# A change to a kernel

A Trainium2 kernel in raw Bass. Each change is traced through the code before it is run; then its result is given, and at the end why.

## The inputs

From the reference program:

~~~python
kernel_name = 'mk_seq_preln_d2_jaxref_r8_92dc67'
~~~

The reference program's inputs, by name, type and shape:

~~~text
L0_attn_x: float32 [8, 512, 128]
L0_attn_wq: float32 [128, 128]
L0_attn_wk: float32 [32, 128]
L0_attn_wv: float32 [32, 128]
L0_attn_wo: float32 [128, 128]
L0_ffn_router_w: float32 [128, 8]
L0_ffn_router_b: float32 [8]
L0_ffn_w1: float32 [8, 128, 1024]
L0_ffn_w2: float32 [8, 512, 128]
L1_attn_W_q: float32 [128, 128]
L1_attn_W_dkv: float32 [128, 32]
L1_attn_W_uk: float32 [32, 128]
L1_attn_W_uv: float32 [32, 128]
L1_attn_W_o: float32 [128, 128]
L1_attn_ln_gamma: float32 [32]
L1_attn_ln_beta: float32 [32]
L1_ffn_gate_w: float32 [8, 128]
L1_ffn_gate_b: float32 [8]
L1_ffn_w1: float32 [8, 128, 512]
L1_ffn_b1: float32 [8, 512]
L1_ffn_w2: float32 [8, 512, 128]
L1_ffn_b2: float32 [8, 128]
~~~

## The kernel

This version passes the check below. Parts that the changes do not touch are left out, as marked.

~~~python
import concourse.bass as bass
from concourse import mybir
from contextlib import ExitStack
from dataclasses import dataclass, field
F32 = mybir.dt.float32
BF16 = mybir.dt.bfloat16
I32 = mybir.dt.int32
ALU = mybir.AluOpType
ACT = mybir.ActivationFunctionType
AX = mybir.AxisListType.X
P = 128
BATCHES, SEQ, DIM = 8, 512, 128
QT = SEQ // P
TILES = BATCHES * QT
HEADS, HD = 16, 8
HALF_HEADS = HEADS // 2
KV0 = 4
LATENT = 32
EXPERTS = 8
FFN = 512
FCH = FFN // P
GB = 4
GT = GB * QT
TOPK = (1, 2)
GROUPS_OF = ((range(0, 4), range(4, 8)), (range(0, 4), range(4, 6), range(6, 7), range(7, 8)))
ALL_GROUPS = tuple((layer, g) for layer in range(2) for g in range(len(GROUPS_OF[layer])))
def half_of(layer, g):
    return GROUPS_OF[layer][g][0] // GB
def of_half(layer, half):
    return [g for g in range(len(GROUPS_OF[layer])) if half_of(layer, g) == half]
def streams(layer, g):
    return len(of_half(layer, half_of(layer, g))) > 1
def is_final(layer, g):
    return g == of_half(layer, half_of(layer, g))[-1]
def slots_done(layer, g):
    tiles = QT * TOPK[layer] * (GROUPS_OF[layer][g][-1] + 1 - half_of(layer, g) * GB)
    return tiles + (EXPERTS - 1) * (1 if is_final(layer, g) else -1)
def slots_in(layer, g):
    same = of_half(layer, half_of(layer, g))
    return slots_done(layer, g) - (slots_done(layer, g - 1) if g > same[0] else 0)
def slots_of_half(layer, half):
    return sum(slots_in(layer, g) for g in of_half(layer, half))
def first_slot(layer, g):
    return sum(slots_in(layer, k) for k in of_half(layer, half_of(layer, g)) if k < g)
SLOTS = tuple(tuple(slots_in(layer, g) for g in range(len(GROUPS_OF[layer]))) for layer in range(2))
MAXSLOTS = max(max(ns) for ns in SLOTS)
HALVES = BATCHES // GB
EPS = 1e-5
SCALE = float(HD) ** -0.5
NEG = -3.0e38
VW = HD + 1
CW = 32
VSTEP = 2 * VW
VROW = VW + HEADS * VSTEP + CW - VSTEP
GROUPS = 6
RUNS_OF_Q = ((0, 3, 0, 0), (3, 2, 1, 0), (5, 1, 2, 0))
RUNS_OF_K = ((5, 1, 0, 0), (3, 2, 0, 1), (0, 3, 0, 1))
PAIRS = HEADS // 2
HALF_PAIRS = PAIRS // 2
ROWS = GROUPS * HD
MASKROWS = ROWS + QT
MAXROWS = MASKROWS + 3
STACKS = 2
UNITS = (((0, 0, 0),), ((1, 0, 0),),
         ((0, 1, 0), (0, 3, 384)), ((1, 1, 0), (1, 3, 384)),
         ((0, 2, 0), (1, 2, 256)))
MASKS = {1: (2, SEQ, (0,)), 3: (2, SEQ, (0, 384)), 4: (1, 256, (0,))}
MASKS_A_QUAD = 4
C_ID, C_FIRST, C_ONE, C_RANK, C_THR, C_SLOT, C_HALF = 0, 128, 256, 264, 272, 288, 328
C_TOKEN = 332
C_EPS, C_MINUS, C_REGION = C_TOKEN + GT, C_TOKEN + GT + QT, C_TOKEN + GT + 2 * QT
C_ALL = C_REGION + EXPERTS
M_UP, M_LOW, M_MASK, M_TRI, MASK_COLS = 0, 128, 256, 320, 448
PAIR_OF_ONES = 1.0 + 0x3F80 / 2.0 ** 23
PAIR_OF_NEG = -(1.0 + 0x61FF61 / 2.0 ** 23) * 2.0 ** 127
BEHIND = 2
EXPD = 10
MAX_UNITS = sum(-(-HALF_PAIRS // (QT // (t + 1))) for t in range(QT))
FILL_SLOTS = 8
REST_LOADS = 15
W1_COLS = (2 * FFN, FFN + FCH + DIM)
W1_RING = (4, 6)
OUT_GROUP = 2
KEPT = 32
ON_THE_WAY = 2
TAKE_BEHIND = 14
APART = 5
DMA = 16
ROW = DIM + 1
RETURNED = 2 * GT * P
REGION = GB * SEQ + P
REGION_TILES = REGION // P
SPARE = EXPERTS - 1
def fills_of(layer):
    return [(g, first) for g, ns in enumerate(SLOTS[layer]) if is_final(layer, g)
            for first in range(0, EXPERTS - 1 if streams(layer, g) else ns, FILL_SLOTS)]
def group_of(layer, b):
    return [g for g, batches in enumerate(GROUPS_OF[layer]) if b in batches][0]
def is_last(layer, b):
    return b == GROUPS_OF[layer][group_of(layer, b)][-1]
def rooms(layer, g):
    return [b % GB for b in GROUPS_OF[layer][g]]
def batch_at(layer, g, x):
    return GROUPS_OF[layer][g][0] // GB * GB + x
def first_tile(layer, g):
    return QT * rooms(layer, g)[0]
def last_row(layer, x):
    return QT * x + QT - 1, TOPK[layer] - 1
# ... lines 109 to 126 left out
def heads_a_bank(t):
    return SEQ // ((t + 1) * P)
LETTERS = {
    "load_rest": "a", "stats": "b", "norm": "c", "turn": "d", "q0": "e", "kv0": "f", "mid": "g", "park": "h", "stacks": "i", "max": "j",
    "load_x": "k", "m_hi": "l", "m_mid": "m", "m_park": "n", "m_load": "o", "score": "p", "load_expert": "q", "values": "r", "fill": "s",
    "normalise": "t", "turn_ctx": "u", "project": "v", "logits": "w", "route": "x", "choose": "y", "places": "z", "scatter": "A",
    "fetch": "B", "turn_rows": "C", "fetch_w1": "D", "first": "E", "second": "F", "combine": "G", "lat": "H", "rotate": "I", "sum": "J",
    "hi": "K", "lat_turn": "L", "v1": "M", "rotate_k": "N", "mark": "O", "send": "P", "tail": "Q", "take_back": "R", "add": "S",
    "store": "T", "load_x 2": "U", "load_x 3": "V", "load_x 4": "W", "load_x 5": "X", "load_x 6": "Y", "load_x 7": "Z", "mark 0": "0",
    "mark 1": "1", "mark 2": "2", "mark 3": "3", "scatter 0": "4", "scatter 1": "5", "scatter 2": "6", "scatter 3": "7", "send 0": "8",
    "send 1": "9", "send 2": "+", "send 3": "-", "add 0": "*", "add 1": "/", "add 2": "=", "add 3": "<", "store 0": ">", "store 1": "!",
    "store 2": "?", "store 3": ".", "stats xn": ",", "stats lat": ":", "stats half": ";", "norm xn": "@", "norm lat": "#", "norm half": "%",
    "turn xn": "&", "turn half": "^",
}
ORDERS = {
    "pe": (
        "&ef&efjjjjjjjjjjjjjljjjjjjjjppppppjjlj&jjpepprjjjfpjjrppjrjpjljjrpj&jpjtjrpjprjjpejpjpjrjjprjpjltpjppjjujfpjvpjplrpjprpp&rjpjejjrp"
        "jptjp^pjpwjprjjprppjlrjjprjpjtjfpjju&pjvpepjjrpprpjprjlpprjpjrjtpjrpjp^jpjpjrjpjrpjpwjptpljjupjfjpvpjp&rjprjjprp^jpjrjpjltjpjwpjpr"
        "ppprjjrrjptplupppvpejjpjfj^jjpwpprrpprzppprppjjp&pjpjtjjjrjlrjejjrjrjjfptjjpupjpjpjlpjvpjjrjpprprjjjCrCEEEEpFtpFECFEFEFFEEEFFEFCEF"
        "pEFFppECEpFEFjEFEFpCFEEFlEFFE^EpFpFjjFpjrjjrjjprjjprjpptwpjupjlprpjvpjr&jjHpjIjrpjIjpprpjtppjLj^pplNMjrjjrjpwjpjrjjprpj&ptpjHupppv"
        "lppIIjjjrjrLjjp^jjpwppjrjjprpjpMlppNrprpjtjrjrjjtjju&vHjpIjpIjp^pwlppprpzppjrrjprpjLpjjpp&jjtpjpjpjjpMpjjlrjHjjrjjrjjNjrppptpppuIv"
        "ppjCCEEEEFFEEFFECFEEFFCELFEFjEFFEjEFCElEFFIjEFpCEFNEFjjFEEFFjjEEFFjjFjrpjrppplrjpjjprjpj^jMptppwjjrpjrjjr&jpjlrpHjppIjptjjpIpu&pjj"
        "rjprpjpvprpjjLprjNppHjlptprpjMpjjIjjrjrjrj^ppltIjjjL&jwHjjpupjjjppppjMpjNpjvjlpprrjrjrjjjIpIpj^jptpwjprjpprp&jjrjprpljLpjjMjtpjNpu"
        "pIjpvpjprpjrjpjrlpjrjjHppj^jpjIjppwtprpLpprpjNzprpprpjprrpjljptjpjujjrjjjrpjpjpjljjpvjpMjpjrjjprpjprpjptpjpjlpprpjpjptpjjrjjujrjpj"
        "vjprpjplrjpj^tjpwpjjrjpj^pjpwjjprppplrrpptpzpupprprpprprppCptpvEpEprprFrErFtFCECEEuEFvFE^FEFFCwEFE^EwFFzFEFEEEFCFEFzCEECEFEFFEFFCF"
        "EEEFEFFEEFCFFEECFEFEEFEFFEFEFCCEFEEFEFFECFEFEFEFCFEEEFEFEFFECFEFEFCFEEEFFEEFEFFECFEFCFEEEFFCEFEFEFCEEFEFEFFCEFEFEFEEFFEFEFEFF"),
    "act": (
        "@degf@gdefgglmppppp@lpdmpeppfggpppp@lprdmpppppep@prplpppmgupfppglppppdmp%erpppdppppplpmpgrp@fpudpgppepppplpprmp%ppppdp@pgrpppplmup"
        "fpppdp%ppdpgrplpmppppprpplupppmpep%gfd@pxpgpppppppprpppdlmergppupfpplpppppmCgErEECpFEFCEFEFEFEpFEFFEECFEFpEpFEpFFEpCEFEFFEF%EpCElF"
        "mFEEdFEpFFpFppprpppuplppm@pdHp%p#pprpKppgLlpmdpKMgpp@prpdppHupplpmpp#%KLpdpppgprppMplpppmrK@ugdpHp%dpplxmKppppp#pg@ppLprppppdppMlm"
        "pHrppppKupgpCppEEC#EFEFFEFECE%FEFFCEELFEFFEFEECElFFFEEKFpgEFCmEFFEEFFEKEFgFFpplpppmprpdMpppp@dlpmprHppp@ppup#pdKppppgLp@rpplKHpmgp"
        "pMp%r#dlppmLdKHppgppppupMp@Kl#gpmp%rppdpKpppppdpgrplLppmMpuppKpgppppl%mrHppdp#ppKxpppLgppppprKppgplmppuppplrmppppMpppppplppprmpppu"
        "p%ppplrmpdpp%pdpppplxpmprpppuppppppprpCppppEppEEr%CEuCEEEdEE%ExdCEEEEExCEECCEEEEEECEEEEECEEEECEEEECEEECEEEECEEECEEEEECECEEEEEEECEC"
        "EEEECEEEECEEEECEEEEEESS"),
    "dve": (
        ",,efefjjjjjjjjjjjjljjjjjjjj,jjjjlj,jejjjfjj,jjjjljjjjjtjjjjjjjjejjljtjjjjvfjlj;,jjjjjtjejjwjjjljjjjjtfjjjvjj;ejjl,jjjjtjjjjjjjwjtj"
        "ljjjvf;jjjjjjjjljjwtjjjjt,lv;jjejjjjwxfyzjjjjjtjljjjjjejjjtjjjfjjjvjjljjjj;EEEtEEEEEEEEEEEEEEjEEElEEEjjjjjjjjjGjGtGjGw,ljjvG;jjj:j"
        "IjjGGGIjjtjj,lGNjjjjjjwjjjtGj:Gvl;IIjjjjjjjjGGjjjwj,GGNGljtjjjtjjjv;jIjI:,jwxlyzjjjjjjjjjjjtjljjjjjjjjjNt:vIjEE;EEEEEEEEEjEjEElEEI"
        "jEENEjjEEjEjEjjjjljjjGGjjjGGt,jjGwjGjjGjGlj,j:jtjIIjGGjjjGGjv,jjjNjlGGGt;j:jjGjIjjjj,ltIjjjjjjwjjj:jjNjvj;ljjjjjIIjjtjwjjjjjljjjtj"
        "Njvj;jIjjjljj:jjjIjwxtyjNzjjljtjjjjjjjjjjljjjvjjjjjjtj00j;0ljjtjjjjjjjjv;jljjjtwjjjj0jwjjxlytzBBvtB;FFtF1BFvF;FFFw1xFywFFFzBFxFyFB"
        "FzBBFFF2FBFFBFFFFF3FFFBFFBFFFFBFFFFBFFFFBFFFFFBFFFFFBFFFBFFFBFFBFFFBFFFFFFFFFFFF*F*******//==<<"),
    "pool": (
        "bbggggmbpppmpbggppppmpbppppmppggppbppmpppppbmgppppgpppbpmppbppgmppppbppgppmpppppbmbpppppgpgppp44p44p4m44444444444ppppppmggbpppmppp"
        "GGGGpGpGpbmGGpbGbppcJppKpgbmJpKgppGGGpGpbpmbJcGpppKpGGgpppJppmbKgbpJbbmpppKpcpg55p55p55p55p55m55pp5555JpKgpppbbcJKgmJpKgpGGpGGppGm"
        "GGpbGGppGGmGbpppbJGGcpKppbgGGJpKmgpppppbbcbJpKmpgppbpJpKgbmpJpppcppKpgmpJppKgppbpmbpJcKppgpppJppKp44m44p4p44g44p4mp4p44p44pp4444mp"
        "ppp4pb44p44bp4m44pp4ppp44m44ppppppp55pppbpp55558855558b5888858855888558866666666777787777888888888888888888888888999999999++++++++"
        "----------------------SS"),
    "sp": (
        "aaaaaaaaaaaaaaahhiihhiinUoVWnXohhqinosiqssnohhssniqosZinhqoYhinqoiqnohhnoiiqnoqhhiDnDoiDDBBnBoDDBDDFBDDDDFFDDDBFDFDDFDDFDDFDnhFhFo"
        "FFissinossnhohsiinoshnohiinoDDDDnoBBBhDDBDhDFDDiFDDBDFDBDFDiDFDFDDDhnDDoFFFFFFhinoinohnhoiiqqqqqnohqqqhnioinhohnioihDDnoDhDDnioino"
        "nonoBBDBDBDDDDDDDDDDBDDBDBDDBDBDDDDBDQDDDDDDBDBDDDDDDBDDBDDDDBDDDDDBDDDDDDBDDBDDDBDDDBDDDBDDDDDDDRDDRRRRRRR>>>>!!?."),
}
BANKS = (
    "6767670240240240240624024024020204207260426027042604240240260420642074620420472404204202467024024607246024670240264026402407427024"
    "7026402420740242074620476207462047204204620420647204027402402402407246072460274260426702420460240246702462046240240274670246072402"
    "6074207427046204204207042064207462604204627042702402470264026402402477024026726476074670426706747206724062470742607267407627647027"
    "4620742604204240204760274072642704720742704274020274026472064627402460240240462704672046720674206472047240720420424076240724062402"
    "6407676247046247067420647204200472042074260420420472407647024024024207420676420670420674267067426760764720674206727467602746072470"
    "2640762402760472604204720420402706472064270420642064620470264206476042704240624026402406274706247042740240724676024760762406204204"
    "0247024026074260402470624702647206420472042072640270642046274062406240427402470246024702467260742042704024062072470247204204204207"
    "4206407204602404204270420742042047204620742047204207402764072046204720472042407247062740724024062746024627476767260676764767662667"
    "6760647672676066476767620676476762760646762767607472767606646762607467672776704672676076767426767076746267670664627670676")
ENGINES = {
    "load_rest": "sp", "load_x": "sp", "fill": "sp", "load_expert": "sp", "stats": "dve pool", "norm": "act", "turn": "pe act",
    "q0": "pe act dve", "kv0": "pe act dve", "lat": "pe act", "lat_turn": "pe act", "v1": "pe act", "rotate": "pe dve", "rotate_k": "pe dve",
    "sum": "pool", "hi": "act pool", "mid": "act pool", "park": "sp", "stacks": "sp", "max": "pe dve", "m_hi": "pe act dve", "m_mid": "act pool",
    "m_park": "sp", "m_load": "sp", "score": "pe act", "values": "pe", "normalise": "pe dve", "turn_ctx": "pe act", "project": "pe dve",
    "logits": "pe dve", "route": "dve act", "choose": "dve", "places": "pe dve", "scatter": "pool", "mark": "dve", "fetch_w1": "sp",
    "fetch": "sp", "turn_rows": "pe act", "first": "pe act", "second": "pe", "send": "pool", "combine": "pool dve", "take_back": "sp",
    "add": "dve", "store": "sp", "tail": "sp"}
SORTED = {"stats": "dve", "norm": "act", "turn": "pe", "mark": "dve", "scatter": "pool", "load_x": "sp", "send": "pool", "add": "dve",
          "store": "sp"}
RING_OF = {kind: "misc" for kind in ("turn", "q0", "kv0", "lat", "rotate", "lat_turn", "v1", "m_hi", "normalise", "values", "turn_ctx",
                                     "project", "logits", "places", "turn_rows", "second")}
RING_OF.update({kind: "pairs" for kind in ("max", "score", "first", "rotate_k")})
XT_KINDS = ("turn", "turn_ctx")
INDIRECT = ("scatter", "combine", "send")
MOST_IN_A_ROW = 2
LOADED = 4
def slot_before(layer, g, x, n):
    slots = [(layer, j, k) for j in range(len(SLOTS[layer])) for k in range(SLOTS[layer][j])]
    k = slots.index((layer, g, x)) - n
    return slots[k] if k >= 0 else None
def apart(s):
    return s.kind == "add" and batch_at(1, s.b, s.x) == APART
def variant(s):
    return s.kind + " " + str(s.x if s.kind in ("stats", "norm", "turn", "load_x") else s.b)
def takes_part(s, engine):
    on = ENGINES[s.kind].split()
    if s.kind == "norm" and s.x == "lat":
        on += ["pool"]
    if s.kind == "score" and s.y in MASKS:
        on += ["pool"]
    if s.kind == "values" and s.y and s.x % 2:
        on += ["act"]
    if s.kind == "first" and s.layer == 0:
        on += ["dve"]
    if s.kind == "fetch" and s.layer:
        on += ["dve"]
    if s.kind == "second":
        on += ["dve"] if s.layer else ["act"]
        if s.layer == 0 and (s.x % OUT_GROUP == OUT_GROUP - 1 or s.x == SLOTS[0][s.b] - 1):
            on += ["sp"]
    if s.kind == "add" and apart(s):
        on = ["act", "pool"]
    return engine in on
def all_steps():
    out = []
    def put(kind, layer=0, b=0, x=None, y=None):
        out.append(Step(kind, layer, b, x, y))
    for b in range(2, BATCHES):
        put("load_x", x=b)
    for n in range(REST_LOADS):
        put("load_rest", x=n)
    for layer in range(2):
        for n in range(len(fills_of(layer))):
            put("fill", layer, x=n)
        for e in range(EXPERTS):
            put("load_expert", layer, e)
        for b in range(BATCHES):
            for x in ("xn", "lat", "half") if layer else ("xn", "half"):
                for kind in ("stats", "norm", "turn") if x != "lat" else ("stats", "norm"):
                    put(kind, layer, b, x)
            for kind in ("lat", "lat_turn", "v1", "rotate_k") if layer else ("q0", "kv0"):
# ... lines 251 to 254 left out
            for f in range(2):
# ... lines 256 to 258 left out
                for t in range(QT):
                    for p0 in range(0, HALF_PAIRS, heads_a_bank(t)):
                        put("max", layer, b, f, (t, p0))
                for kind in ("m_hi", "m_mid", "m_park", "m_load"):
                    put(kind, layer, b, f)
# ... lines 264 to 272 left out
        for g in range(len(SLOTS[layer])):
            for kind in ("route", "choose", "places"):
                put(kind, layer, g)
            if streams(layer, g) and is_final(layer, g):
                put("tail", layer, g)
            for k in range(TOPK[layer]):
# ... lines 279 to 283 left out
            for j in range(SLOTS[layer][g]):
                for kind in ("fetch_w1", "first", "second", "send") if layer else ("fetch_w1", "first", "second"):
                    put(kind, layer, g, j)
            for q in range((SLOTS[layer][g] + 3) // 4):
# ... lines 288 to 299 left out
class Plan:
# ... lines 301 to 303 left out
        self.orders = {engine: [] for engine in ORDERS}
# ... lines 305 to 314 left out
    def rings_by_number(self):
        turn_of = {}
        for s in self.steps:
            name, size = {"score": ("expd", EXPD), "fetch": ("fetch", 2), "turn_rows": ("turn_rows", 2), "first": ("first", 2),
                          "second": ("kept", KEPT) if s.layer else ("out", 3), "fetch_w1": (f"w1{s.layer}", W1_RING[s.layer]), "combine": ("gathered", 4)
                          }.get(s.kind, (None, 1))
            if name and (s.kind != "second" or s.layer or s.x % OUT_GROUP == 0):
                k = turn_of.get(name, 0)
                s.slot, s.turn = k % size, k // size
                turn_of[name] = k + 1
    def users_of_xt(self, s):
        if s.kind == "turn_ctx":
            return [self.of("project", s.layer, s.b)]
        if s.x == "half":
            return [self.of("logits", s.layer, s.b)]
        if s.layer == 0:
            return [self.of("q0", 0, s.b), self.of("kv0", 0, s.b)]
        return [self.of("lat", 1, s.b), self.of("rotate", 1, s.b, "q", 1)]
    def group_before(self, layer, b):
        k = ALL_GROUPS.index((layer, group_of(layer, b)))
        return next(((j, g) for j, g in reversed(ALL_GROUPS[:k]) if b % GB in rooms(j, g)), None)
    def last_combine(self, layer, g):
        return self.of("combine", layer, g, rooms(layer, g)[-1], last_row(layer, rooms(layer, g)[-1]))
    def last_first(self, s):
        return self.of("first", s.layer, s.b, min(4 * s.x + 3, SLOTS[s.layer][s.b] - 1))
    def read_orders(self):
        number = dict.fromkeys(SORTED, 0)
        for engine, letters in ORDERS.items():
            queues = {}
            for s in self.steps:
                if (s.kind not in SORTED or apart(s)) and takes_part(s, engine):
                    queues.setdefault(LETTERS[s.kind], []).append(s)
                elif SORTED.get(s.kind) == engine and takes_part(s, engine):
# ... lines 348 to 368 left out
    def take_banks(self):
        banks = iter(BANKS)
        for s in self.orders["pe"]:
            if s.kind not in RING_OF or (s.kind == "values" and (s.y or s.x % 2)):
                continue
            if s.kind == "first" and s.layer and s.x % 2:
# ... lines 375 to 381 left out
    def fill_banks(self):
        self.read_out, self.told, self.inside = [0] * 8, [0] * 8, [None] * 8
        for s in self.orders["pe"]:
            if s.kind == "values" and (s.y or s.x % 2):
                s.uses = self.of("values", s.layer, s.b, s.x - s.x % 2, 0).uses
            else:
                s.uses = [self.fill(bank, s.kind != "values", banks) for bank, banks in s.uses]
    def fill(self, bank, told, banks):
        self.read_out[bank] += 1
        self.told[bank] += told
        use = Use(bank, [], self.read_out[bank], self.told[bank])
        for i in range(bank, bank + banks):
            if self.inside[i] and (self.inside[i].bank, self.inside[i].after) not in use.needs:
                use.needs.append((self.inside[i].bank, self.inside[i].after))
            self.inside[i] = use
        return use
    def order(self, engine):
        return self.orders[engine]
    def of(self, kind, layer=0, b=0, x=None, y=None):
        return self.place[kind, layer, b, x, y]
    def numbered(self, kind):
        return sorted((s for s in self.steps if s.kind == kind), key=lambda s: s.n)
def two_layers(nc, d):
    with ExitStack() as ctx:
        def sb(name, shape, dt=F32):
            return ctx.enter_context(nc.sbuf_tensor(name, shape, dt))
        def sem(name):
            return ctx.enter_context(nc.semaphore(name))
        def sems(name, n):
            return [sem(f"{name}{i}") for i in range(n)]
        plan = Plan()
        of = plan.of
        X = sb("X", [P, TILES, DIM])
# ... lines 415 to 429 left out
        router_b = sb("router_b", [P, 2, EXPERTS])
        w2 = [sb(f"w2_{layer}", [P, EXPERTS, FFN]) for layer in range(2)]
        tanh_a = w2[1][:, 0, :]
        rows_out = [w2[1][:, 1 + i, 0:OUT_GROUP * P] for i in range(3)]
        gathered = [w2[1][:, 4, i * DIM:(i + 1) * DIM] for i in range(4)]
        kept = [w2[0][:, i // QT, i % QT * DIM:(i % QT + 1) * DIM] for i in range(KEPT)]
        w1_space = sb("w1_now", [P, W1_RING[0] * W1_COLS[0]])
        w1_now = [[w1_space[:, i * W1_COLS[layer]:(i + 1) * W1_COLS[layer]] for i in range(W1_RING[layer])] for layer in range(2)]
        q_stack = [sb(f"q_stack{i}", [P, PAIRS, SEQ], BF16) for i in range(STACKS)]
        k_stack = [sb(f"k_stack{i}", [P, PAIRS, SEQ], BF16) for i in range(STACKS)]
# ... lines 440 to 443 left out
        rows_t = [sb(f"rows_t{i}", [P, SEQ])[:, :] for i in range(2)]
        hidden_t = [sb(f"hidden_t{i}", [P, SEQ])[:, :] for i in range(2)]
        xn_half = sb("xn_half", [P, GT, ROW])
        xn = sb("xn", [P, QT, DIM])
# ... lines 448 to 463 left out
        R = [route_space[:, i, :].rearrange("p (t e) -> p t e", t=GT) for i in range(6)]
# ... lines 465 to 480 left out
        psum = ctx.enter_context(nc.psum_tensor("psum", [P, 8, SEQ], F32))
        bank = [psum[:, i, :] for i in range(8)]
        def values_of(i, heads):
            return values[i][:, :, VW:VW + heads * VSTEP].rearrange("p t (h w) -> p t h w", w=VSTEP)
        def dram(name, shape, dt=F32):
            return nc.dram_tensor(name, shape, dt, kind="Internal").ap()
# ... lines 487 to 496 left out
        full, read = sems("bank_full", 8), sems("bank_read", 8)
        values_made = sem("values_made")
        constants_made = sem("constants_made")
        settled, var_made, rest_made = sem("settled"), sem("var_made"), sem("rest_made")
        route_begun, chosen_made, placed, experts_known = (sem(n) for n in ("route_begun", "chosen_made", "placed", "experts_known"))
        combined, places_known, marked, added = (sem(n) for n in ("combined", "places_known", "marked", "added"))
        hi_made, mid_made, values_in = sem("hi_made"), sem("mid_made"), sem("values_in")
        max_hi, max_mid, tanh_made = sem("max_hi"), sem("max_mid"), sem("tanh_made")
        route_exp, normed = sem("route_exp"), sem("normed")
        values_set, zeroed, lat_made = sem("values_set"), sem("zeroed"), sem("lat_made")
        rs_made, stats_made, paused = sem("rs_made"), sem("stats_made"), sem("paused")
        lat_scaled, lo_made, summed, max_lo, masked = sem("lat_scaled"), sem("lo_made"), sem("summed"), sem("max_lo"), sem("masked")
        rows_set = sems("rows_set", STACKS)
        x_loaded = sems("x_loaded", BATCHES)
        consts_loaded, attention_loaded, rest_loaded = sem("consts_loaded"), sem("attention_loaded"), sem("rest_loaded")
        w2_loaded, filled = sems("w2_loaded", 2), sems("filled", 2)
        w1_fetched = [sems(f"w1_fetched{layer}", W1_RING[layer]) for layer in range(2)]
        parked = {(n, i): sem(f"{n}_parked{i}") for n in "qk" for i in range(STACKS)}
        stacked = {(n, i, f): sem(f"{n}_stacked{i}{f}") for n in "qkm" for i in range(STACKS) for f in range(2)}
        max_parked = sems("max_parked", 2)
        back_loaded = sems("back_loaded", BATCHES)
        scattered, gathered_in = sems("scattered", GB), sems("gathered_in", 4)
        sent_back = sems("sent_back", KEPT)
        weighed, added_apart = sem("weighed"), sem("added_apart")
        fetched, stored, out_stored = sems("fetched", 2), sems("stored", 3), sem("out_stored")
        tails_set = sem("tails_set")
        REST_LOADED = REST_LOADS * DMA
        W2_LOADED = EXPERTS * DMA
        FILLED = [len(fills_of(layer)) * DMA for layer in range(2)]
        def batch_of(s):
            return s.layer * BATCHES + s.b
        def stack_of(s):
            return batch_of(s) % STACKS
        def stack_turn(s):
            return batch_of(s) // STACKS + 1
        def split_of(s):
            return {"q0": "q", "kv0": "k"}.get(s.kind, s.x)
        def parks_done(s):
            done = 0
            for k in range(stack_of(s), batch_of(s) + 1, STACKS):
                done += DMA * 3
            return done
        def stacks_done(name, k):
            return sum(4 * DMA if name == "k" and j < BATCHES else 2 * DMA for j in range(k % STACKS, k + 1, STACKS))
        def scores_of_earlier(s):
            k = batch_of(s) - STACKS
            quad = 3 if s.layer == 1 and k < BATCHES else 2 * s.x + 1
            return of("score", k // BATCHES, k % BATCHES, quad, len(UNITS) - 1)
        xt_users = plan.users["xt"]
        max_parks = plan.numbered("m_park")
        turns, firsts, seconds = (plan.numbered(kind) for kind in ("turn_rows", "first", "second"))
        def values_ready(layer, b):
            if layer == 0:
                return values_in, b + 1
            u = of("v1", 1, b).uses[0]
            return read[u.bank], u.after
        def values_used(layer, b):
            k = layer * BATCHES + b - 3
            return of("values", k // BATCHES, k % BATCHES, 3, 1).n // 2 + 1 if k >= 0 else 0
        def kv_of(layer, h):
            return h // (HEADS // KV0) if layer == 0 else h
        def k_of(layer, pair):
            return pair // (PAIRS // KV0) if layer == 0 else pair
        def rows_of_group(layer, g, q):
            return min(4, SLOTS[layer][g] - 4 * q)
        def rows_sent(layer, g, x):
            return sum(DMA * QT * TOPK[j] for j, k in ALL_GROUPS[:ALL_GROUPS.index((layer, g)) + 1] if x in rooms(j, k))
        def marks_sent(g, x):
            return rows_sent(1, g, x) - DMA * QT
        def gathers_made(g, x):
            return of("combine", 0, g, x, last_row(0, x)).n + 1
        def stores_before(head):
            out = 0
            for s in plan.numbered("second"):
                if s.x % OUT_GROUP == 0 and s.layer == 0 and s.slot == head.slot and s.turn < head.turn:
                    out += DMA
            return out
        def stores_made(g):
            out = [0, 0, 0]
            for s in plan.numbered("second"):
                if s.x % OUT_GROUP == 0 and s.layer == 0 and s.b <= g:
                    out[s.slot] += DMA
            return out
        def sends_made(g):
            out = [0] * KEPT
            for s in plan.numbered("second"):
                if s.layer == 1 and s.b <= g:
                    out[s.slot] += DMA
            return out
        def rows_landed(s):
            out = 0
            for k in plan.numbered("fetch"):
                if k.slot == s.slot and k.n <= s.n:
                    out += DMA * (rows_of_group(k.layer, k.b, k.x) if streams(k.layer, k.b) else 1)
            return out
        def places_read(s):
            return sum((SLOTS[1][g] + 3) // 4 for g in range(s.b)) + s.x + 1
        def adds_made(s):
            return sum(not apart(k) and k.n <= s.n for k in plan.numbered("add"))
        def taken_back(b, k):
            first = (2 * b + k) * SEQ
            return scratch[:, first:first + SEQ].rearrange("p (t d) -> p t d", t=QT)
        def tiles_of(layer, g):
            return slice(first_tile(layer, g), first_tile(layer, g) + QT * len(rooms(layer, g)))
        def gate_of(layer, g, t, k):
            return gates[half_of(layer, g)][k][:, t:t + 1]
        def row_of(layer, g, t, k):
            return rows_of[half_of(layer, g)][k][:, t:t + 1]
        block = ctx.enter_context(nc.Block())
        @block.sync
        def _(sp):
            def load_batch(b):
                sp.dma_start(X[:, QT * b:QT * b + QT, :], d["x"].rearrange("b (t p) d -> b p t d", p=P)[b]).then_inc(x_loaded[b], DMA)
            def values_at(table, first, n, high):
                found = nc.values_load_multi_w_load_instructions(
                    table[0:1, first:first + n], engines=[mybir.EngineType.SP], min_val=0, max_val=high,
                    skip_runtime_bounds_check_because="the table is made on the chip of counts that cannot leave these bounds")
                return list(found[1])
            load_batch(0)
# ... lines 616 to 631 left out
            for s in plan.order("sp"):
# ... lines 633 to 638 left out
                elif s.kind == "fill":
                    g, first = fills_of(s.layer)[s.x]
                    n = min(FILL_SLOTS, (SPARE if streams(s.layer, g) else SLOTS[s.layer][g]) - first)
                    region = sorted_in[s.layer][half_of(s.layer, g)][EXPERTS * REGION if streams(s.layer, g) else 0:, :]
                    out = region[first * P:(first + n) * P, :]
                    if s.layer == 0:
# ... lines 645 to 696 left out
                elif s.kind == "load_expert":
                    e = s.b
                    if s.layer and e == 0:
                        sp.wait_ge(combined, plan.last_combine(0, len(SLOTS[0]) - 1).n + 1)
                    sp.dma_start(w2[s.layer][:, e, :].rearrange("p (c n) -> p c n", c=FCH),
                                 d[f"w2_{s.layer}"][e].rearrange("(c p) n -> p c n", p=P)).then_inc(w2_loaded[s.layer], DMA)
                elif s.kind == "fetch_w1":
                    if s.x == 0:
                        sp.wait_ge(experts_known, ALL_GROUPS.index((s.layer, s.b)) + 1)
# ... lines 706 to 716 left out
                    if ON_THE_WAY <= s.x < W1_RING[s.layer]:
                        before = of("fetch_w1", s.layer, s.b, s.x - ON_THE_WAY)
                        sp.wait_ge(w1_fetched[s.layer][before.slot], DMA * (before.turn + 1))
                    if s.layer == 1 and (s.b, s.x) == (0, 0):
                        u = of("first", 0, len(SLOTS[0]) - 1, SLOTS[0][-1] - 1).uses[-1]
                        sp.wait_ge(full[u.bank], u.filled)
                    sp.dma_start(w1_now[s.layer][s.slot][:, :],
                                 d[f"w1_{s.layer}"][bass.ds(e, 1), :, :].rearrange("a p n -> p (a n)")).then_inc(w1_fetched[s.layer][s.slot], DMA)
                elif s.kind == "tail":
# ... lines 726 to 730 left out
                elif s.kind == "fetch":
# ... lines 732 to 735 left out
                    if s.n >= 2:
                        u = turns[s.n - 2].uses[0]
                        sp.wait_ge(full[u.bank], u.filled)
                        if turns[s.n - 2].layer == 1:
                            sp.wait_ge(places_known, places_read(turns[s.n - 2]))
                    if streams(s.layer, s.b):
                        if s.x == 0:
                            sp.wait_ge(experts_known, ALL_GROUPS.index((s.layer, s.b)) + 1)
# ... lines 744 to 796 left out
            def pause():
                if pauses[0]:
                    pool.wait_ge(paused, pauses[0])
                pool.tensor_tensor(r_small[:, 2, 0:QT], consts[:, C_EPS:C_EPS + QT], consts[:, C_HALF:C_HALF + QT], ALU.add).then_inc(paused, 1)
                pauses[0] += 1
# ... lines 802 to 882 left out
        def _(pe):
            def room(u):
                for n, value in u.needs:
                    pe.wait_ge(read[n], value)
# ... lines 887 to 889 left out
            for s in plan.order("pe"):
# ... lines 891 to 938 left out
                elif s.kind == "v1":
# ... lines 940 to 944 left out
                    ins.then_inc(full[u.bank], 1)
                elif s.kind == "max":
                    f, (t, p0) = s.x, s.y
                    width, n = (t + 1) * P, heads_a_bank(t)
# ... lines 949 to 965 left out
                elif s.kind == "m_hi":
                    v = of("max", layer, b, s.x, (QT - 1, HALF_PAIRS - 1)).uses[0]
                    pe.wait_ge(read[v.bank], v.after)
                    room(u)
# ... lines 970 to 1043 left out
                elif s.kind == "first":
                    r = of("turn_rows", layer, b, s.x // 4)
                    w = of("fetch_w1", layer, b, s.x)
                    if s.x == 0:
                        pe.wait_ge(w2_loaded[layer], W2_LOADED)
# ... lines 1049 to 1055 left out
                    for n, v in enumerate(s.uses):
                        room(v)
                        for c in range(FCH):
                            ins = pe.matmul(bank[v.bank][:, c * P:(c + 1) * P], w1_now[layer][w.slot][:, n * FFN + c * P:n * FFN + (c + 1) * P], rows)
                        ins.then_inc(full[v.bank], 1)
                elif s.kind == "second":
# ... lines 1062 to 1065 left out
                    e = reg.pop((layer, b, s.x))
                    for k in range(FCH):
                        ins = pe.matmul(bank[u.bank][:, 0:P], hidden_t[h.slot][:, k * P:(k + 1) * P],
                                        w2[layer][:, bass.ds(e, 1), k * DIM:(k + 1) * DIM].rearrange("p a n -> p (a n)"),
                                        start=(k == 0), stop=(k == FCH - 1))
                    ins.then_inc(full[u.bank], 1)
        @block.scalar
        def _(act):
            def copy(out, in_):
                return act.activation(out, in_, ACT.Copy)
# ... lines 1076 to 1078 left out
            for s in plan.order("act"):
# ... lines 1080 to 1170 left out
                        v = plan.numbered("normalise")[s.n // 4 - 1].uses[0]
                        act.wait_ge(full[v.bank], v.filled)
                    copy(ctx_raw[:, :], bank[u.bank]).then_inc(read[u.bank], 1)
                elif s.kind == "route":
                    act.wait_ge(route_begun, s.n + 1)
                    tiles = tiles_of(layer, b)
                    act.activation(R[1][:, tiles, :], R[0][:, tiles, :], ACT.Exp).then_inc(route_exp, 1)
                elif s.kind == "turn_rows":
                    act.wait_ge(full[u.bank], u.filled)
                    if s.n >= 2:
                        v = plan.last_first(turns[s.n - 2]).uses[-1]
                        act.wait_ge(full[v.bank], v.filled)
                    n = rows_of_group(layer, b, s.x) * P
                    copy(rows_t[s.slot][:, 0:n], bank[u.bank][:, 0:n]).then_inc(read[u.bank], 1)
                elif s.kind == "first" and layer == 0:
                    act.wait_ge(full[u.bank], u.filled)
                    if s.n:
                        v = firsts[s.n - 1].uses[0]
                        act.wait_ge(read[v.bank], v.after)
                    act.activation(tanh_a, bank[u.bank], ACT.Tanh, scale=0.5).then_inc(tanh_made, 1)
                elif s.kind == "first":
                    w = w1_now[1][of("fetch_w1", 1, b, s.x).slot]
                    act.wait_ge(full[u.bank], u.filled)
                    if s.n >= 2:
                        v = seconds[s.n - 2].uses[0]
                        act.wait_ge(full[v.bank], v.filled)
                    for c in range(FCH):
                        ins = act.activation(hidden_t[s.slot][:, c * P:(c + 1) * P], bank[u.bank][:, c * P:(c + 1) * P], ACT.Relu,
                                             bias=w[:, FFN + c:FFN + c + 1])
                    ins.then_inc(read[u.bank], 1)
                elif s.kind == "add":
                    g, x, k = s.b, s.x, s.y
                    act.wait_ge(back_loaded[batch_at(1, g, x)], 2 * DMA)
                    for t in range(QT):
                        row = taken_back(batch_at(1, g, x), k)[:, t, :]
                        ins = act.activation(row, row, ACT.Identity, scale=gate_of(1, g, QT * x + t, k))
                    ins.then_inc(weighed, 1)
                elif s.kind == "second":
                    x = s.x % OUT_GROUP
                    head = of("second", 0, b, s.x - x)
                    act.wait_ge(full[u.bank], u.filled)
                    if x == 0 and stores_before(head):
                        act.wait_ge(stored[head.slot], stores_before(head))
                    copy(rows_out[head.slot][:, x * P:(x + 1) * P], bank[u.bank][:, 0:P]).then_inc(read[u.bank], 1)
        @block.vector
        def _(dve):
            made = [0]
            def settle(ins):
                made[0] += 1
                ins.then_inc(settled, 1)
                dve.wait_ge(settled, made[0])
            def tt(out, a, b, op):
                return dve.tensor_tensor(out, a, b, op)
            def reduce(out, in_, op, negate=False):
                return dve.tensor_reduce(out=out, in_=in_, axis=AX, op=op, negate=negate)
# ... lines 1226 to 1230 left out
            for s in plan.order("dve"):
# ... lines 1232 to 1295 left out
                elif s.kind == "rotate_k":
# ... lines 1297 to 1300 left out
                    tt(rot[1][:, :], bank[u.bank + 1], sin_t[:, :], ALU.mult).then_inc(read[u.bank], 1)
                elif s.kind == "max":
                    f, (t, p0) = s.x, s.y
                    n = heads_a_bank(t)
# ... lines 1305 to 1308 left out
                    reduce(neg_max[f][:, 2 * p0:2 * (p0 + n), t].rearrange("p (j k) -> p k j", k=2),
                           psum[:, u.bank:u.bank + 2, 0:n * (t + 1) * P].rearrange("p k (j n) -> p k j n", j=n),
                           ALU.max, negate=True).then_inc(read[u.bank], 1)
                elif s.kind == "m_hi":
                    dve.wait_ge(max_hi, s.n + 1)
# ... lines 1314 to 1340 left out
                elif s.kind == "route":
# ... lines 1342 to 1346 left out
                    if layer == 1:
                        dve.wait_ge(combined, plan.last_combine(0, group_of(0, GROUPS_OF[1][g][-1])).n + 1)
                    settle(reduce(m, logits[:, tiles, :], ALU.max))
                    tt(R[0][:, tiles, :], logits[:, tiles, :], m.unsqueeze(2).to_broadcast(shape), ALU.subtract).then_inc(route_begun, 1)
                elif s.kind == "choose":
# ... lines 1352 to 1354 left out
                    def wide(ap):
                        return ap.unsqueeze(2).to_broadcast(shape)
# ... lines 1357 to 1360 left out
                    for k in range(TOPK[layer]):
                        settle(reduce(m, cur, ALU.max))
                        tt(gates[half_of(layer, g)][k][:, tiles], m, total, ALU.mult)
                        settle(tt(r2, cur, wide(m), ALU.is_ge))
                        settle(tt(r3, r2, consts[:, C_RANK:C_RANK + EXPERTS].unsqueeze(1).to_broadcast(shape), ALU.mult))
                        settle(reduce(vm, r3, ALU.max))
                        settle(tt(onehot[k][:, tiles, :], r3, wide(vm), ALU.is_equal))
                        if k + 1 < TOPK[layer]:
# ... lines 1369 to 1377 left out
                elif s.kind == "places":
                    g, n, shape, mine = b, EXPERTS * GT, [P, EXPERTS, GT], tiles_of(layer, b)
                    def et(ap):
                        return ap.rearrange("p (e t) -> p e t", e=EXPERTS)
# ... lines 1382 to 1393 left out
                    settle(dve.tensor_copy(counts, et(r0)[:, :, GT - 1]))
                    if streams(layer, g):
                        region = consts[:, C_REGION:C_REGION + EXPERTS]
                        base, ends = (region if g == of_half(layer, half_of(layer, g))[0] else e_small[:, 4, :]), e_small[:, 3, :]
# ... lines 1398 to 1401 left out
                    settle(reduce(tiles, et(r2), ALU.add))
                    if streams(layer, g):
                        settle(tt(counts[0:1, :], tiles[0:1, :], taken[:, 0:EXPERTS], ALU.subtract))
                        settle(dve.tensor_tensor_scan(cum[0:1, :], consts[0:1, C_ONE:C_ONE + EXPERTS], counts[0:1, :], 0.0, ALU.mult, ALU.add))
# ... lines 1406 to 1411 left out
                    settle(dve.scalar_tensor_tensor(out=et(r3), in0=base.unsqueeze(2).to_broadcast(shape),
                                                    scalar=1.0 if streams(layer, g) else float(P), in1=et(r5), op0=ALU.mult, op1=ALU.add))
                    places = et(r3).rearrange("p e t -> p t e")
                    for k in range(TOPK[layer]):
# ... lines 1416 to 1423 left out
                    settle(tt(sc, slots.unsqueeze(2).to_broadcast([1, ns, EXPERTS]), cum[0:1, :].unsqueeze(1).to_broadcast([1, ns, EXPERTS]), ALU.is_ge))
                    if streams(layer, g):
                        by_slot = slot_jump[:, 0:ns * EXPERTS].rearrange("p (j e) -> p j e", e=EXPERTS)
                        settle(dve.scalar_tensor_tensor(out=jump[:, :], in0=taken[:, 1:EXPERTS + 1], scalar=float(REGION_TILES), in1=tiles[0:1, :],
                                                        op0=ALU.add, op1=ALU.subtract))
                        settle(tt(by_slot, sc, jump[:, :].unsqueeze(1).to_broadcast([1, ns, EXPERTS]), ALU.mult))
                        settle(reduce(slot_f[:, 0:ns], by_slot, ALU.add))
                        settle(dve.scalar_tensor_tensor(out=slot_f[:, 0:ns], in0=slot_f[:, 0:ns], scalar=taken[:, 0:1], in1=slots,
                                                        op0=ALU.add, op1=ALU.add))
                        settle(dve.tensor_copy(tile_at[:, j:j + ns], slot_f[:, 0:ns]))
                        settle(dve.tensor_copy(e_small[:, 4, :], ends))
                        if is_final(layer, g):
                            settle(dve.tensor_copy(ends_at[:, :], ends[0:1, :]))
                        else:
                            settle(dve.tensor_scalar(take_to[:, 1:EXPERTS + 1], cum[0:1, :], float(ns), None, ALU.min, ALU.bypass))
                            settle(tt(counts[0:1, :], take_to[:, 1:EXPERTS + 1], take_to[:, 0:EXPERTS], ALU.subtract))
                            settle(tt(taken[:, 0:EXPERTS], taken[:, 0:EXPERTS], counts[0:1, :], ALU.add))
                    settle(reduce(slot_f[:, 0:ns], sc, ALU.add))
                    settle(dve.tensor_scalar(slot_f[:, 0:ns], slot_f[:, 0:ns], float(EXPERTS - 1), None, ALU.min, ALU.bypass))
                    dve.tensor_copy(expert_of[half_of(layer, g)][:, j:j + ns], slot_f[:, 0:ns]).then_inc(experts_known, 1)
                elif s.kind == "first" and layer == 0:
                    a, g = s.uses
                    dve.wait_ge(tanh_made, s.n + 1)
                    dve.wait_ge(full[g.bank], g.filled)
                    if s.n >= 2:
                        v = seconds[s.n - 2].uses[0]
                        dve.wait_ge(full[v.bank], v.filled)
                    dve.scalar_tensor_tensor(out=hidden_t[s.slot], in0=tanh_a, scalar=1.0, in1=bank[a.bank], op0=ALU.add,
                                             op1=ALU.mult).then_inc(read[a.bank], 1)
                    dve.wait_ge(read[a.bank], a.after)
                    dve.scalar_tensor_tensor(out=hidden_t[s.slot], in0=bank[g.bank], scalar=0.5, in1=hidden_t[s.slot], op0=ALU.mult,
                                             op1=ALU.mult).then_inc(read[g.bank], 1)
                elif s.kind == "second":
                    dve.wait_ge(full[u.bank], u.filled)
                    if s.turn:
                        dve.wait_ge(sent_back[s.slot], DMA * s.turn)
                    tt(kept[s.slot], bank[u.bank][:, 0:P], w1_now[1][of("fetch_w1", 1, b, s.x).slot][:, FFN + FCH:FFN + FCH + DIM],
                       ALU.add).then_inc(read[u.bank], 1)
                elif s.kind == "combine":
                    g, (t, k) = b, s.y
                    row = X[:, GROUPS_OF[0][g][0] // GB * GT + t, :]
                    dve.wait_ge(gathered_in[s.slot], DMA * (s.turn + 1))
                    if s.n:
                        dve.wait_ge(combined, s.n)
                    dve.scalar_tensor_tensor(out=row, in0=gathered[s.slot], scalar=gate_of(0, g, t, k), in1=row,
                                             op0=ALU.mult, op1=ALU.add).then_inc(combined, 1)
def constants():
    import numpy as np
    c = np.zeros((P, C_ALL), np.float32)
    p = np.arange(P)
    c[:, C_ID:C_ID + P] = np.eye(P)
    masks = np.zeros((P, MASK_COLS), np.float32)
    half = p % (P // 2)
    masks[:, M_UP:M_UP + P] = p[None, :] == half[:, None]
    masks[:, M_LOW:M_LOW + P] = p[None, :] == half[:, None] + P // 2
    masks[:, M_MASK:M_MASK + P // 2] = np.where(p[None, 0:P // 2] > half[:, None], NEG, 0.0)
    masks[:, M_TRI:M_TRI + P] = p[:, None] < p[None, :]
    c[:, C_FIRST:C_FIRST + P] = p[None, :] % GT != 0
    c[:, C_ONE:C_ONE + EXPERTS] = 1.0
# ... lines 1483 to 1499 left out
    cos_t = np.tile(np.concatenate([cos, cos], 0), (HEADS, 1))
    sin_t = np.tile(np.concatenate([-sin, sin], 0), (HEADS, 1))
# ... lines 1502 to 1504 left out
def kernel(**inputs):
# ... lines 1506 to 1508 left out
    a = {k: np.asarray(v) for k, v in inputs.items()}
    w1_1 = np.concatenate([a["L1_ffn_w1"], a["L1_ffn_b1"].reshape(EXPERTS, FCH, P).transpose(0, 2, 1),
                           np.broadcast_to(a["L1_ffn_b2"][:, None, :], (EXPERTS, P, DIM))], axis=2)
    swap = [h * HD + (x + HD // 2) % HD for h in range(HEADS) for x in range(HD)]
# ... lines 1513 to 1526 left out
    d = {k: nc.dram_tensor(f"in_{k}", v.shape, mybir.dt.from_np(v.dtype), kind="ExternalInput").ap() for k, v in arrays.items()}
    d["out"] = nc.dram_tensor("out_0", (BATCHES, SEQ, DIM), F32, kind="ExternalOutput").ap()
# ... lines 1529 to 1532 left out
~~~

## The check

Each version is built for the chip and then run in the instruction-level simulator with its race detector on. The run must end, and the outputs must be finite and agree with the reference within bounds. A version can fail by a data race, a semaphore race, a deadlock, NaN or inf, wrong values, a read of memory that it has not written, or a refusal by the build. The simulator fills memory that was never written with NaN and refuses most reads of bytes that still belong to an earlier tile. The race detector takes semaphore waits and drains, with what follows from them, as order. Queue order serves between TensorE's matmuls and transposes, except in the row-tile case below; on another engine it does not order a compute instruction's write after an earlier compute instruction's read, whatever the distance. It also counts as data races, when nothing orders them, two engines on one PSUM bank and 32-partition quadrant, reads included; two matmuls from different row tiles of one tiling mode into one bank and quadrant; and two Pool instructions in which different Q7 cores both read or both write the same 16 partitions, the cores being counted from each operand's start partition. A wait on an engine's compute instruction covers its earlier compute instructions. Most reads of SBUF or PSUM bytes last written under another tensor's name are refused, padding included.

## Change 1, to the kernel above

~~~diff
--- before.py
+++ after.py
@@ -156,15 +156,17 @@
         "mFEEdFEpFFpFppprpppuplppm@pdHp%p#pprpKppgLlpmdpKMgpp@prpdppHupplpmpp#%KLpdpppgprppMplpppmrK@ugdpHp%dpplxmKppppp#pg@ppLprppppdppMlm"
         "pHrppppKupgpCppEEC#EFEFFEFECE%FEFFCEELFEFFEFEECElFFFEEKFpgEFCmEFFEEFFEKEFgFFpplpppmprpdMpppp@dlpmprHppp@ppup#pdKppppgLp@rpplKHpmgp"
         "pMp%r#dlppmLdKHppgppppupMp@Kl#gpmp%rppdpKpppppdpgrplLppmMpuppKpgppppl%mrHppdp#ppKxpppLgppppprKppgplmppuppplrmppppMpppppplppprmpppu"
-        "p%ppplrmpdpp%pdpppplxpmprpppuppppppprpCppppEppEEr%CEuCEEEdEE%ExdCEEEEExCEECCEEEEEECEEEEECEEEECEEEECEEECEEEECEEECEEEEECECEEEEEEECEC"
-        "EEEECEEEECEEEECEEEEEESS"),
+        "p%ppplrmpdpp%pdpppplxpmprpppuppppppprpCppppEppEEr%CEuCEEEdEE%ExdCEEEEExCEECCEEEEEECEEEEECEEEECEEEECEEECEECEECEEECCEEEECCEECEECEECE"
+        "EESS"
+    ),
     "dve": (
         ",,efefjjjjjjjjjjjjljjjjjjjj,jjjjlj,jejjjfjj,jjjjljjjjjtjjjjjjjjejjljtjjjjvfjlj;,jjjjjtjejjwjjjljjjjjtfjjjvjj;ejjl,jjjjtjjjjjjjwjtj"
         "ljjjvf;jjjjjjjjljjwtjjjjt,lv;jjejjjjwxfyzjjjjjtjljjjjjejjjtjjjfjjjvjjljjjj;EEEtEEEEEEEEEEEEEEjEEElEEEjjjjjjjjjGjGtGjGw,ljjvG;jjj:j"
         "IjjGGGIjjtjj,lGNjjjjjjwjjjtGj:Gvl;IIjjjjjjjjGGjjjwj,GGNGljtjjjtjjjv;jIjI:,jwxlyzjjjjjjjjjjjtjljjjjjjjjjNt:vIjEE;EEEEEEEEEjEjEElEEI"
         "jEENEjjEEjEjEjjjjljjjGGjjjGGt,jjGwjGjjGjGlj,j:jtjIIjGGjjjGGjv,jjjNjlGGGt;j:jjGjIjjjj,ltIjjjjjjwjjj:jjNjvj;ljjjjjIIjjtjwjjjjjljjjtj"
         "Njvj;jIjjjljj:jjjIjwxtyjNzjjljtjjjjjjjjjjljjjvjjjjjjtj00j;0ljjtjjjjjjjjv;jljjjtwjjjj0jwjjxlytzBBvtB;FFtF1BFvF;FFFw1xFywFFFzBFxFyFB"
-        "FzBBFFF2FBFFBFFFFF3FFFBFFBFFFFBFFFFBFFFFBFFFFFBFFFFFBFFFBFFFBFFBFFFBFFFFFFFFFFFF*F*******//==<<"),
+        "FzBBFFF2FBFFBFFFFF3FFFBFFBFFFFBFFFEFBFEFFFBEEFFFFEFBFEFFEFFBEFEFFBFEFFBEFFBEFFEFBEFFEFFFEFFEFFEFFEF*F*******//==<<"
+    ),
     "pool": (
         "bbggggmbpppmpbggppppmpbppppmppggppbppmpppppbmgppppgpppbpmppbppgmppppbppgppmpppppbmbpppppgpgppp44p44p4m44444444444ppppppmggbpppmppp"
         "GGGGpGpGpbmGGpbGbppcJppKpgbmJpKgppGGGpGpbpmbJcGpppKpGGgpppJppmbKgbpJbbmpppKpcpg55p55p55p55p55m55pp5555JpKgpppbbcJKgmJpKgpGGpGGppGm"
@@ -209,6 +211,8 @@
     return slots[k] if k >= 0 else None
 def apart(s):
     return s.kind == "add" and batch_at(1, s.b, s.x) == APART
+def on_vector(s):
+    return s.kind == "first" and s.layer == 1 and streams(1, s.b) and s.x % 2 == 1
 def variant(s):
     return s.kind + " " + str(s.x if s.kind in ("stats", "norm", "turn", "load_x") else s.b)
 def takes_part(s, engine):
@@ -221,6 +225,8 @@
         on += ["act"]
     if s.kind == "first" and s.layer == 0:
         on += ["dve"]
+    if on_vector(s):
+        on = ["pe", "dve"]
     if s.kind == "fetch" and s.layer:
         on += ["dve"]
     if s.kind == "second":
@@ -1453,6 +1459,15 @@
                     dve.wait_ge(read[a.bank], a.after)
                     dve.scalar_tensor_tensor(out=hidden_t[s.slot], in0=bank[g.bank], scalar=0.5, in1=hidden_t[s.slot], op0=ALU.mult,
                                              op1=ALU.mult).then_inc(read[g.bank], 1)
+                elif s.kind == "first":
+                    w = w1_now[1][of("fetch_w1", 1, b, s.x).slot]
+                    dve.wait_ge(full[u.bank], u.filled)
+                    v = seconds[s.n - 2].uses[0]
+                    dve.wait_ge(full[v.bank], v.filled)
+                    for c in range(FCH):
+                        ins = dve.tensor_scalar(hidden_t[s.slot][:, c * P:(c + 1) * P], bank[u.bank][:, c * P:(c + 1) * P],
+                                                w[:, FFN + c:FFN + c + 1], 0.0, ALU.add, ALU.max)
+                    ins.then_inc(read[u.bank], 1)
                 elif s.kind == "second":
                     dve.wait_ge(full[u.bank], u.filled)
                     if s.turn:
~~~

### Trace

1. Hunks in order.
   - `ORDERS["act"]`: the last two lines are rewritten, with fewer `E` (`first`) letters.
   - `ORDERS["dve"]`: the last line gains `E` letters among the layer 1 `F` (`second`) and `B` (`fetch`) letters. The `pe`, `pool` and `sp` orders and `BANKS` stay.
   - `on_vector(s)`: true for layer 1 `first`, streaming group, odd `x`.
   - `takes_part`: such a step is on `["pe", "dve"]`.
   - Vector block: a new `first` branch touches `hidden_t[s.slot]`, `bank[u.bank]`, a column of `w1_now[1]`, `full` and `read`.

2. Which steps move? For layer 1, `half_of` gives 0, 1, 1, 1, so groups 1, 2 and 3 stream. `slots_done` gives 32+7=39 for group 0, 16-7=9 for group 1, 24-7=17 for group 2 and 32+7=39 for group 3. The slots are therefore 39, 9, 8 and 22. Odd `x` counts are 4, 4 and 11, together 19. The `E` letters in the new last `dve` line also come to 19. Layer 0 `first` steps precede them in the `E` queue, and their letters are untouched.

3. Do the `F` and `B` letters still fit? There are 39+9+8+22=78 layer 1 seconds and 10+3+2+6=21 fetches. The `B` letters number 21 and keep their places between the same `F` runs. Those runs are 4, 4, 5, 5, 3, 3, 2, 3 in both versions after the third `B` following `3`. The last long run is where a hand count is least sure, and could be off by one letter. What `read_orders` does with a shortage is left out, so no finding rests on it.

4. Does the vector branch shadow another? `elif s.kind == "first" and layer == 0` stands before it, so the new `elif s.kind == "first"` sees layer 1 only. Group 0 and even steps never reach it because `takes_part` gives them no `dve`. The scalar branch likewise receives no moved step, because `on = ["pe", "dve"]` replaces `pe act`. The later `second` test concerns another kind. Each moved step has one reader.

5. Are the operands legal? `tensor_scalar(hidden_t[...], bank[...], w[:, FFN + c:FFN + c + 1], 0.0, ALU.add, ALU.max)` reads one fp32 PSUM tensor [128,128], a [128,1] fp32 pointer scalar in SBUF and an immediate, and writes SBUF. The Trainium skill (VectorE: DVE Perf Modes) allows a [P,1] operand and a PSUM source. The value is max(x+b, 0), the same as `Relu` with bias. Columns 512 to 515 hold `L1_ffn_b1`; the concatenation in `kernel` puts FCH bias columns just after the 512 weight columns.

6. Who writes the bytes read? The bank comes from `pe.matmul`, whose last instruction has `ins.then_inc(full[v.bank], 1)`; the branch waits `full[u.bank]` at `u.filled`. The bias column lies in the same `w1_now` slot that those matmuls read. The PE wait for that load is in a left-out part, and the former scalar branch had only the same `full` wait. The order goes DMA, PE, full, then reader, whatever engine reads.

7. Can `hidden_t` be overwritten early? Take global first n using slot n%2. Second n-2 was its last reader. The branch waits `full[v.bank]` of `seconds[s.n - 2]`, a completed matmul, which closes the write after read. Writer n-2 may now be on ScalarE or VectorE. Second n-2 consumes what it wrote, so its completion follows that write too, through PE. The omitted `s.n >= 2` guard matters only for early numbers; the first moved step is far later.

8. Does PE still learn that `hidden_t` is ready? The wait stands in left-out lines before `second`. The plan's counter for `first` is `read[u.bank]` at `u.after`, and the new branch raises it by 1 on its fourth instruction. The increment and bank are identical to the scalar form. Waiting on the fourth covers the three before it, by the check's rule that a wait on an engine's compute instruction covers its earlier compute instructions.

9. Can `read[bank]` be raised by two engines in an uncertain order? `fill` gives each use a `needs` entry naming the previous occupant's `after`, and `room(v)` waits for it before the matmul. The next occupant cannot be full until the previous read is counted, so the next increment follows. ScalarE and VectorE increments of it come in a fixed order. No semaphore race follows.

10. Do two engines meet on one bank? An even `first` may be on ScalarE while an odd one is on VectorE. `take_banks` treats odd layer 1 `first` steps specially, partly left out. Each still has its own use: if it were the same bank, `room` would separate the two; if it were the neighbour, the banks differ. PE filling against VectorE reading is separated by `full` and `room`.

11. Can the weight slot be refilled under the bias read? The ring is 6. The VectorE `second` of the same `x` reads the same slot later on the same engine, and it waits on PE, which waited on this `first`. Any release tied to that second therefore also covers the moved read. The exact SP wait is left out, but its counters do not change.

12. Does the VectorE order deadlock? Number group 1 to 3 slots 0 to 38 through. Moved steps are 1, 3, 5, 7, 10, 12, 14, 16, 18, ..., 38. First trips: after 39 `F` letters come E1, F0, B, F1, E3, F2, F3, F4, B, E5, E7, F5. E1 waits for the last second of group 0, already consumed. E7 waits for `full` of second 5. Second 5 needs E5, which is earlier, and a bank whose earlier users up to F4 are done. It does not need F5.

13. Middle trip: F14, B, E16, F15, E18, F16. E18 wants second 16 full; that needs E16, done, and earlier bank readers through F15, done. Fetch letters also suffice: group 3 index letters begin before F10, ahead of E18, and the last `B` precedes E28, while rows for local slot 20 are needed only from step 37.

14. Last trips: ..., E34, F, F, E36, F, E38, F, `*`, F. Each E stands ahead of its own F and at most about one second behind the one whose `full` it needs. PE can fill second 36 without F36 having run, because filling precedes reading. No cycle appears. The ScalarE side only loses blocking entries. Its `C` letters carry about two `E` each, which suits four slots per row group with two even ones; the tail has four `E` after the last `C`, for local 14, 16, 18 and 20.

15. Are VectorE neighbours safe? The moved step before `second` writes `hidden_t`, while `second` writes `kept[...]` and reads another bank, so nothing is shared but read-only `w1_now`. `settled` is not raised by the new branch, so `made[0]` stays exact. Against layer 0, `hidden_t` writers are long past. No tensor is added.

16. Weighing. No data race, semaphore race or illegal operand appears. The riskiest new access is the VectorE write to `hidden_t[s.slot]`, closed by `dve.wait_ge(full[v.bank], v.filled)` on `seconds[s.n - 2]`. The residual risk is in the rewritten order strings, either a letter short or an unseen bank dependence, which would show as a hang or a build failure. The forecast is that the version passes.

Verdict before the run: it passes the check (chance of passing: 82 in 100).

### Result

The version passed the check. It also gave the right result on a Trainium2 chip.

## Why change 1 passed

A near version failed with a data race:

~~~text
PsumBankConflict: PSUM bank conflict (core 0): Activation READ(psum) and the earlier DVE READ(psum) both use PSUM bank 2, partitions 0-31, and nothing orders them: the earlier instruction is DVE instruction #1276 and engine Activation is only synchronized with DVE instructions through #1274.
[cut]
~~~

From that version to this one (the hunks that bear on the fault; 5 others are left out):

~~~diff
--- before.py
+++ after.py
@@ -222,6 +224,8 @@
     if s.kind == "values" and s.y and s.x % 2:
         on += ["act"]
-    if s.kind == "first" and (s.layer == 0 or streams(1, s.b)):
+    if s.kind == "first" and s.layer == 0:
         on += ["dve"]
+    if on_vector(s):
+        on = ["pe", "dve"]
     if s.kind == "fetch" and s.layer:
         on += ["dve"]
@@ -1199,8 +1201,5 @@
                         v = seconds[s.n - 2].uses[0]
                         act.wait_ge(full[v.bank], v.filled)
-                    shared = streams(1, b)
-                    for c in range(FCH // 2 if shared else FCH):
-                        if shared and c == FCH // 2 - 1:
-                            act.wait_ge(others_made, s.n - first_shared.n + 1)
+                    for c in range(FCH):
                         ins = act.activation(hidden_t[s.slot][:, c * P:(c + 1) * P], bank[u.bank][:, c * P:(c + 1) * P], ACT.Relu,
                                              bias=w[:, FFN + c:FFN + c + 1])
@@ -1466,8 +1465,8 @@
                     v = seconds[s.n - 2].uses[0]
                     dve.wait_ge(full[v.bank], v.filled)
-                    for c in range(FCH // 2, FCH):
+                    for c in range(FCH):
                         ins = dve.tensor_scalar(hidden_t[s.slot][:, c * P:(c + 1) * P], bank[u.bank][:, c * P:(c + 1) * P],
                                                 w[:, FFN + c:FFN + c + 1], 0.0, ALU.add, ALU.max)
-                    ins.then_inc(others_made, 1)
+                    ins.then_inc(read[u.bank], 1)
                 elif s.kind == "second":
                     dve.wait_ge(full[u.bank], u.filled)
~~~

The risky place is handing `first` to a second reader of a PSUM bank. Here `on = ["pe", "dve"]` removes ScalarE from each moved step. VectorE waits `full[u.bank]`, reads all four chunks, and only then executes `ins.then_inc(read[u.bank], 1)`. PE's `room` waits on that count through `u.needs` before a later use of the bank, and the next reader needs that use to be full. ScalarE and VectorE reads of one bank use are therefore never concurrent.

The near version kept both engines on each shared step. ScalarE read chunks 0 and 1 while VectorE read chunks 2 and 3 of the same `bank[u.bank]`. ScalarE waited on `others_made` only when `c == FCH // 2 - 1`, so its chunk 0 read had no order against VectorE's two reads. The message fits: Activation READ and DVE READ on bank 2, with DVE #1276 unordered and Activation synchronized only through #1274. The pair is likely chunk 0 against a `tensor_scalar` of the same `first`. Disjoint columns do not help.

The deciding rule is in the message and the check: two engines on one bank and 32-partition quadrant, reads included. The Trainium skill's PSUM page also reports two colliding readers raising `PSUM_COLLISION` on trn2. The near version on a chip is not run.

The trace in hindsight. The forecast was right. Steps 4 and 9 decided it: one reader per moved step, and `room` ordering successive bank uses.

Step 14 is false twice. "E36, F, E38" should be E36, F35, F36, E38, so F36 runs before E38. "four `E` after the last `C`, for local 14, 16, 18 and 20" should be three, for 16, 18 and 20. Neither changes the deadlock argument.

Recounting confirms 39, 9, 8 and 22 slots, 78 seconds, 21 fetches, 19 moved steps and 39 `F` letters before the first moved `E`.

Steps 10 and 12 lean on the partly left-out `take_banks`; steps 6, 8 and 11 lean on left-out PE or SP waits. The passing run settles the doubt about the order strings for this version.

To carry over. When PSUM evacuation moves to or is shared with another engine, check that only one engine reads each bank use, or that every read, not just the last, is ordered against the other engine's. Disjoint columns of one bank give no protection.
